# A change to a kernel

A Trainium2 kernel in raw Bass. Each change is traced through the code before it is run; then its result is given, and at the end why.

## The inputs

From the reference program:

~~~python
kernel_name = 'mk_conv_attn_hybrid_d4_conv_nchw128_r4_25f6aa'
~~~

The reference program's inputs, by name, type and shape:

~~~text
x: float32 [16, 32, 16, 16]
L0_conv_w_theta: float32 [4, 32]
L0_conv_w_phi: float32 [4, 32]
L0_conv_w_g: float32 [16, 32]
L0_conv_w_o: float32 [32, 16]
L0_conv_gamma: float32 [1]
L1_conv_gamma: float32 [32]
L1_conv_beta: float32 [32]
L1_conv_W_in: float32 [128, 32]
L1_conv_conv_w: float32 [64, 1, 4]
L1_conv_conv_b: float32 [64]
L1_conv_W_x: float32 [34, 64]
L1_conv_W_dt: float32 [64, 2]
L1_conv_b_dt: float32 [64]
L1_conv_A_log: float32 [64, 16]
L1_conv_D_skip: float32 [64]
L1_conv_W_out: float32 [32, 64]
L1_conv_W_p: float32 [32, 32]
L1_conv_b_p: float32 [32]
L1_conv_s1: float32 [1]
L1_conv_s2: float32 [1]
L2_attn_Wq: float32 [256, 32]
L2_attn_Wk: float32 [256, 32]
L2_attn_Wv: float32 [256, 32]
L2_attn_Wu: float32 [32, 256]
L2_attn_bu: float32 [32]
L2_ffn_router_w: float32 [32, 8]
L2_ffn_router_b: float32 [8]
L2_ffn_expert_w: float32 [8, 32, 32]
L2_ffn_expert_b: float32 [8, 32]
L3_attn_edge_index: int32 [2, 1048576]
L3_attn_edge_values: float32 [1048576]
L3_attn_positions: float32 [65536, 3]
L3_attn_qkv_w: float32 [32, 96]
L3_attn_qkv_b: float32 [96]
L3_attn_proj_w: float32 [32, 32]
L3_attn_proj_b: float32 [32]
L3_attn_gate_w: float32 [4, 1]
L3_attn_gate_b: float32 [4]
L3_ffn_ffn_w1: float32 [33, 19, 32, 128]
L3_ffn_ffn_b1: float32 [33, 19, 128]
L3_ffn_ffn_w2: float32 [33, 19, 128, 32]
L3_ffn_ffn_b2: float32 [33, 19, 32]
L3_ffn_wq: float32 [33, 19, 32, 32]
L3_ffn_wk: float32 [33, 19, 32, 32]
L3_ffn_wv: float32 [33, 19, 32, 32]
L3_ffn_wo: float32 [33, 19, 32, 32]
L3_ffn_attn_mask: bool [33, 19]
L3_ffn_ffn_mask: bool [33, 19]
~~~

## The kernel

This version passes the check below. Parts that the changes do not touch are left out, as marked.

~~~python
from contextlib import ExitStack
import concourse.bass as bass
from concourse import mybir
ALU = mybir.AluOpType
ACT = mybir.ActivationFunctionType
F32 = mybir.dt.float32
BF16 = mybir.dt.bfloat16
I32 = mybir.dt.int32
U32 = mybir.dt.uint32
U8 = mybir.dt.uint8
AX_X = mybir.AxisListType.X
P = 128
C = 32
G = P // C
J = 4
N = 256
NT = J * N
HALF = 512
# ... lines 19 to 21 left out
def hybrid_kernel(nc, a, out):
    with ExitStack() as ctx:
        def sb(name, shape, dt=F32):
            return ctx.enter_context(nc.sbuf_tensor(name, shape, dt))
        def sem(name):
            return ctx.enter_context(nc.semaphore(name))
        ps = ctx.enter_context(nc.psum_tensor("ps", [P, 8, HALF], F32))
        def bank(k, n=1):
            return ps[:, k:k + n, :].rearrange("p a b -> p (a b)")
        ident = sb("ident", [P, P])
# ... lines 32 to 38 left out
        X = sb("X", [P, NT])
        xn = sb("xn", [P, NT])
        sq = sb("sq", [P, NT])
        rstd = sb("rstd", [P, NT])
# ... lines 43 to 64 left out
        S = 16
        PARTS = 3
        BC = PARTS * 2 * S
        w_rows = sb("w_rows", [P, 2, PARTS, 2, S])
        pick_state = sb("pick_state", [BC, S, 2, 64], BF16)
        less_1 = sb("less_1", [BC, 1])
        less_2 = sb("less_2", [BC, 1])
        skip_diag = sb("skip_diag", [P, P])
        late = sb("late", [P, 32 * P])
        parts = late[0:BC, :].bitcast(BF16).rearrange("p (k t) -> p k t", k=2)
        wout_nat = sb("wout_nat", [P, C])
        wout_t = sb("wout_t", [P, C])
        work = sb("work", [P, 23 * NT])
        def area(at, n):
            return work[:, at * NT:(at + n) * NT]
        theta = area(0, 1)
        pool_w = area(1, 1)
        phi_bd = area(2, 1).rearrange("p (j g m) -> p j g m", j=J, g=G)
        gp_bd = area(3, 1).rearrange("p (j g m) -> p j g m", j=J, g=G)
        att = area(4, 2)
        att_t = area(6, 2)
        vb = area(8, 1)
        mx0 = sb("mx0", [P, 32])
        sm0 = sb("sm0", [P, 32])
        rs0 = sb("rs0", [P, 32])
        xi_pad = work[:, 0:16 * 259].rearrange("p (b t) -> p b t", b=B)
        u_act = area(5, 4)
        z_act = area(9, 4)
# ... lines 93 to 99 stand in the diff
        dBu = sb("dBu", [P, 2, NT])
        hst = sb("hst", [P, 2, NT])
        h_buf = [hst[:, 0, :], hst[:, 1, :], area(22, 1)]
        hC = sb("hC", [P, 2, NT])
        b_sb = sb("b_sb", [P, 2, NT])
        bn6 = sb("bn6", [P, J, 6])
        bn2 = sb("bn2", [P, J, 2])
        rs4 = sb("rs4", [P, J])
        H2 = 8
        WT = N // C
        wq2 = sb("wq2", [C, H2, C])
        wk2 = sb("wk2", [C, H2, C])
# ... lines 112 to 124 left out
        vm_buf = [area(12, 1)[:, k * HALF:(k + 1) * HALF] for k in range(2)]
# ... lines 126 to 135 left out
        TT = 2 * J
        lg = area(16, 1)[:, 0 * N:1 * N].rearrange("p (t e) -> p t e", e=E2)
        sel_a = area(16, 1)[:, 1 * N:2 * N].rearrange("p (t e) -> p t e", e=E2)
        sel_b = area(16, 1)[:, 2 * N:3 * N].rearrange("p (t e) -> p t e", e=E2)
        gate = area(16, 1)[:, 3 * N:4 * N].rearrange("p (t e) -> p t e", e=E2)
        top1 = sb("top1", [P, TT * G])
        top2 = sb("top2", [P, TT * G])
        mix = [area(14 + k, 1) for k in range(2)]
        EDGES = a["L3_attn_edge_values"].shape[0]
        EF = EDGES // P
        EC = NT
        NCH = EF // EC
# ... lines 148 to 154 stand in the diff
        SYMBOL = 6
        SPACE = SYMBOL + 1
        PLANES = 4
        e_row = dA[:, :, :].bitcast(I32)
        e_col = dBu[:, :, :].bitcast(I32)
        e_x = hst[:, 0, :].bitcast(I32)
        e_u = hst[:, 1, :]
        e_key = hC[:, 0, :]
        cand = hC[:, 1, 0:SEG]
        k_a = hC[:, 1, SEG:2 * SEG].bitcast(I32)
        k_b = hC[:, 1, 2 * SEG:3 * SEG].bitcast(I32)
        k_key = hC[:, 1, 3 * SEG:4 * SEG].bitcast(I32)
# ... lines 167 to 179 left out
        weight = sb("weight", [P, 1], I32)
# ... lines 181 to 183 left out
        row_hot = [halves(t[:, :, :]).rearrange("p (s r) -> p s r", r=N) for t in (dA, dBu)]
# ... lines 185 to 187 left out
        planes = area(22, 1).rearrange("p (g r) -> p g r", g=G)
        inv_i = hC[:, 1, 0:G * 2 * C].rearrange("p (g c) -> p g c", g=G).bitcast(I32)
        symbols = hC[:, 1, G * 2 * C:G * 2 * C * PLANES].rearrange("p (g k c) -> p g k c", g=G, c=2 * C)
        g_row = dBu[:, 0, 0:GW].bitcast(I32)
        g_col = dBu[:, 1, 0:GW].bitcast(I32)
# ... lines 193 to 220 left out
        k3 = work[:, 6 * NT:6 * NT + J * BL * G * KN].rearrange("p (s g k) -> p s g k", g=G, k=KN)
        q3 = area(2, 4).rearrange("p (s h q) -> p s h q", h=H3, q=C)
        flat2 = lambda t: t[:, :, :].rearrange("p a b -> p (a b)")
        v3 = [flat2(dA), flat2(dBu)]
        vm3 = [flat2(hst), flat2(hC)]
        s3 = [work[:, (14 + 2 * k) * NT:(14 + 2 * k) * NT + G * BL * KN] for k in range(2)]
# ... lines 227 to 242 left out
        p4 = area(8, 1)[:, 0:HALF]
        pt4 = area(9, 1)[:, 0:HALF]
        y4 = area(10, 1)
        w4 = area(11, 1)[:, 0:4 * C].rearrange("p (k c) -> p k c", c=C)
        w1_4 = area(11, 1)[:, HALF:HALF + F]
        w2_4 = area(11, 1)[:, HALF + F:HALF + F + C]
        b1_4 = area(11, 1)[:, HALF + F + C:HALF + F + C + 1]
        b2_4 = area(11, 1)[:, HALF + F + C + 8:HALF + F + C + 9]
# ... lines 251 to 289 left out
        planes_ps = sem("planes_ps")
        planes_sb = sem("planes_sb")
        planes_t = sem("planes_t")
# ... lines 293 to 388 left out
        x2_ps = sem("x2_ps")
        x12 = sem("x12")
        xz_ps = sem("xz_ps")
        xi_used = sem("xi_used")
        z_used = sem("z_used")
        conv0 = sem("conv0")
        conv_done = sem("conv_done")
        u_sb = sem("u_sb")
        dt_ps = sem("dt_ps")
        dt_parts = sem("dt_parts")
        dt_log = sem("dt_log")
        dt_sb = sem("dt_sb")
# ... lines 401 to 411 stand in the diff
        y_ps = sem("y_ps")
        dA_zero = sem("dA_zero")
        dA_sb = sem("dA_sb")
        dbu_done = sem("dbu_done")
        scan_done = sem("scan_done")
        hc_done = sem("hc_done")
        gated = sem("gated")
        mo_ps = sem("mo_ps")
        wp_ps = sem("wp_ps")
        x_new = sem("x_new")
        stored = sem("stored")
        block = ctx.enter_context(nc.Block())
# ... lines 424 to 454 left out
        def load_w2():
            col = lambda v: v.rearrange("(c o) -> c o", o=1)
            for dst, name in ((wq2, "Wq"), (wk2, "Wk"), (wv2, "Wv")):
                yield dst[:, :, :], a["L2_attn_" + name].rearrange("(h e) c -> e h c", e=C)
# ... lines 459 to 493 left out
        def step_weights(at, names, vectors):
            for dst, name in names:
                src = a["L3_ffn_" + name].rearrange("b o x y -> (b o) x y")[bass.ds(at, 1), :, :] \
                    .rearrange("o x y -> (o x) y")
                yield dst, src if src.shape[0] == P else broadcast_rows(src, G)
            for dst, name in vectors:
                src = a["L3_ffn_" + name].rearrange("b o x -> (b o) x")[bass.ds(at, 1), :] \
                    .rearrange("o x -> x o")
                yield dst, src if src.shape[0] == P else broadcast_rows(src, G)
# ... lines 503 to 511 left out
        def hold(eng, s_, value):
            eng.wait_ge(s_, value)
            eng.sem_inc(loop_passed, 1)
        def chained(eng, chain):
            count = [0]
            def link(ins):
                count[0] += 1
                ins.then_inc(chain, 1)
                eng.wait_ge(chain, count[0])
            return link
        def weigh_planes(eng, k, q):
            r = slice(CHUNK * q, CHUNK * (q + 1))
            return eng.tensor_tensor(plane_hot[k],
# ... lines 525 to 532 stand in the diff
                         a["x"].rearrange("(j g) c h w -> (g c) j (h w)", g=G)).then_inc(dma_x, 16)
            def load_edges(first, end):
                for c in range(first, end):
                    if c >= 2:
                        sp.wait_ge(e_used, 2 * (c - 1))
                    for k, dst in ((0, e_row), (1, e_col)):
                        src = a["L3_attn_edge_index"][k, :].rearrange("(p f) -> p f", p=P)
                        sp.dma_start(dst[:, c % 2, :], src[:, c * EC:(c + 1) * EC]).then_inc(dma_e[c % 2], 16)
            load_edges(0, 2)
            sp.wait_ge(zeroed, 2)
            for dst, src in load_w0():
                sp.dma_start(dst, src).then_inc(dma_w0, 16)
            with nc.allow_non_contiguous_dma("small transposed weights"):
                for dst, src in load_w1():
                    sp.dma_start(dst, src).then_inc(dma_w1, 16)
            load_edges(2, NCH)
            sp.wait_ge(w2_zero, 1)
            with nc.allow_non_contiguous_dma("small biases"):
                for dst, src in load_w2():
                    sp.dma_start(dst, src).then_inc(dma_w2, 16)
            sp.wait_ge(w3_zero, 1)
            with nc.allow_non_contiguous_dma("small biases and column slices"):
                for dst, src in load_w3():
                    sp.dma_start(dst, src).then_inc(dma_w3, 16)
            sp.wait_ge(ex_zero, 1)
            for dst, src in load_experts():
                sp.dma_start(dst, src).then_inc(dma_ex, 16)
# ... lines 560 to 565 left out
            with sp.Fori(0, ROUNDS) as outer:
                with sp.If_ne(active, 0):
                    with sp.Fori(0, ROUNDS) as inner:
                        i = outer * ROUNDS + inner
                        with sp.If_ne(active, 0):
# ... lines 571 to 573 left out
                            with nc.allow_non_contiguous_dma("small biases"):
                                with sp.If(attends > 0):
                                    for dst, src in load_attention_step(at):
                                        sp.dma_start(dst, src).then_inc(dma_fa, 16)
                                with sp.Else():
                                    sp.sem_inc(dma_fa, N_STEP)
                                with sp.If(feeds > 0):
                                    for dst, src in load_feeding_step(at):
                                        sp.dma_start(dst, src).then_inc(dma_f, 16)
# ... lines 583 to 591 left out
        def _(pool):
# ... lines 593 to 597 left out
            link(nc.gpsimd.memset(ident[:, :], 0.0))
            link(nc.gpsimd.affine_select(out=ident[:, :], in_=ident[:, :], compare_op=ALU.not_equal,
# ... lines 600 to 617 left out
            for g in range(G):
                r = slice(C * g, C * g + C)
                link(nc.gpsimd.iota(weight[r, :], pattern=[[0, 1]], base=127 + 2 - 16 * SPACE,
# ... lines 621 to 626 left out
            link(nc.gpsimd.tensor_tensor(centerer[:, :], ident[:, :], averager[:, :], ALU.subtract))
            for g in range(G):
                nc.gpsimd.tensor_copy(
                    permuter[:, C * g:C * g + C].rearrange("p (k i) -> p k i", i=8),
                    ident[:, C * g:C * g + C].rearrange("p (i k) -> p k i", k=4))
# ... lines 632 to 639 left out
                                             fill=1.0, base=0, pattern=[[-1, C]], channel_multiplier=1))
            nc.gpsimd.memset(zero_bf[:, :], 0.0).then_inc(consts, 1)
            pool.wait_ge(consts, 2)
            pool.wait_ge(dma_w1, n_w1)
            for k in range(2):
                for part in range(PARTS):
                    for v in range(2):
                        last = nc.gpsimd.tensor_scalar(
                            w_rows[:, k, part, v, :], wx_t[:, 2 + k * S:2 + (k + 1) * S],
                            half_mask[:, 64 * v:64 * v + 1], None, ALU.mult)
            link(last)
            link(nc.gpsimd.memset(less_1[:, :], -1.0))
# ... lines 652 to 657 stand in the diff
            for t in (w_km, r_bd):
                link(nc.gpsimd.memset(t[:, :, :], 0.0))
            nc.gpsimd.tensor_copy(ident_bf[:, :], ident[:, :]).then_inc(w2_zero, 1)
            link(nc.gpsimd.memset(win_mask[:, :], 0.0))
            for h in range(G):
                r = slice(C * h, C * h + C)
                link(nc.gpsimd.affine_select(out=win_mask[r, 0:C], in_=win_mask[r, 0:C], compare_op=ALU.is_gt,
                                             fill=-1e30, base=0, pattern=[[-1, C]], channel_multiplier=1))
                link(nc.gpsimd.affine_select(out=win_mask[r, C:2 * C], in_=win_mask[r, C:2 * C],
                                             compare_op=ALU.is_ge, fill=-1e30, base=0, pattern=[[1, C]],
                                             channel_multiplier=-1))
            pool.wait_ge(bd0_ready, 1)
# ... lines 670 to 692 left out
            def gather(i, done=gathered):
                nc.gpsimd.indirect_dma_start(
                    out=hit[:, i // C, 0, i % C:i % C + 1], out_offset=None,
                    in_=a["L3_attn_edge_values"].rearrange("(e o) -> e o", o=1),
                    in_offset=bass.IndirectOffsetOnAxis(ap=tab_i[:, i:i + 1], axis=0)).then_inc(done, 16)
            for i in range(J * S):
                j, n = i // S, i % S
                if n == 0:
                    pool.wait_ge(dtu_sb, j + 1)
                pool.wait_ge(b_copied, i + 1)
                if i >= 2:
                    pool.wait_ge(scan_done, i - 1)
                nc.gpsimd.tensor_tensor(dBu[:, i % 2, :], dtu[:, j * NT:(j + 1) * NT], b_sb[:, i % 2, :],
# ... lines 706 to 715 stand in the diff
            nc.gpsimd.memset(e_bd, 0.0).then_inc(ex_zero, 1)
            pool.wait_ge(over_sb, 1)
            more = pool.value_load(over_i[0:1, 0:1], min_val=0, max_val=P)
            with pool.If(more > 0):
                pool.wait_ge(gathered, 16 * EARLY)
                with pool.Fori(0, EDGES // (P * GW)) as t:
                    for k, dst in ((0, g_row), (1, g_col)):
                        src = a["L3_attn_edge_index"][k, :].rearrange("(t p f) -> t p f", p=P, f=GW)
                        nc.gpsimd.dma_start(dst, src[bass.ds(t, 1), :, :].rearrange(
                            "o p f -> (o p) f")).then_inc(gen_in, 16)
                    pool.wait_ge(gen_done, t + 1)
                    pool.sem_inc(gen_passed, 1)
                pool.wait_ge(tab_dve, 2)
                for i in range(EARLY):
                    gather(i, gathered_again)
                pool.wait_ge(gathered_again, 16 * EARLY)
            for u in range(16):
                for i in range(EARLY + 2 * u, EARLY + 2 * u + 2):
                    gather(i)
# ... lines 735 to 747 left out
            for h in range(H3):
                for k, dst in ((0, wgt), (1, msk)):
                    nc.gpsimd.dma_start(dst[C * h:C * h + C, :, 0:C],
# ... lines 751 to 755 left out
        def _(act):
            act.wait_ge(proj0, 1)
            nc.scalar.activation(theta, bank(0, 2), ACT.Copy).then_inc(theta_sb, 1)
            act.wait_ge(vb_ps, 1)
            nc.scalar.activation(vb, bank(0, 2), ACT.Copy).then_inc(vb_sb, 1)
# ... lines 761 to 763 left out
            nc.scalar.activation(att_t, bank(0, 4), ACT.Copy).then_inc(attT_sb, 1)
# ... lines 765 to 769 left out
            def inverse_root(dst, src, eps):
                link(nc.scalar.activation(dst, src, ACT.Ln, bias=eps[:, :]))
                return nc.scalar.activation(dst, dst, ACT.Exp, scale=-0.5)
# ... lines 773 to 784 left out
            for i in range(8):
# ... lines 786 to 788 left out
                dst = xi_pad[:, g + 8 * jp:g + 8 * jp + 5:4, 3:259]
                nc.scalar.activation(dst, bank(k).rearrange("p (j n) -> p j n", n=N),
                                     ACT.Copy).then_inc(xi_used, 1)
                act.wait_ge(xz_ps, 2 * i + 2)
                nc.scalar.activation(z_act.rearrange("p (b n) -> p b n", n=N)
                                     [:, g + 8 * jp:g + 8 * jp + 5:4, :],
                                     bank(k + 1).rearrange("p (j n) -> p j n", n=N),
                                     ACT.Silu).then_inc(z_used, 1)
            act.wait_ge(conv0, 1)
            act.wait_ge(xi_used, 8)
            nc.scalar.activation(u_act.rearrange("p (b t) -> p b t", b=B), xi_pad[:, :, 0:N],
                                 ACT.Identity, bias=conv_b[:, :],
                                 scale=conv_w[:, 0:1]).then_inc(conv0, 1)
            for j in range(J):
# ... lines 803 to 816 stand in the diff
                pre = bank(2 * (j % 2), 2)
                nc.scalar.activation(dt_act[:, r], pre, ACT.Abs, bias=b_dt[:, :])
                nc.scalar.activation(dtu[:, r], pre, ACT.Relu, bias=b_dt[:, :]).then_inc(dt_parts, 1)
            act.wait_ge(dt_parts, J)
            link(nc.scalar.activation(dt_act, dt_act, ACT.Exp, scale=-1.0))
# ... lines 822 to 852 stand in the diff
            for g in range(G):
                r = slice(C * g, C * g + C)
                nc.scalar.activation(w_km[r, :, r], bank(6)[r, 0:H2 * C].rearrange("p (h c) -> p h c", c=C),
                                     ACT.Copy, scale=float(C) ** -0.5)
            nc.scalar.activation(w_vu[:, :], bank(7)[:, 0:H2 * C], ACT.Copy).then_inc(w2_sb, 1)
            norm_steps(3, eps5)
            act.wait_ge(normed, 2)
            act.wait_ge(alone_zero, 1)
            for g in range(2):
                r = slice(C * g, C * g + C)
                nc.scalar.activation(alone[r, g, :], xn[r, :], ACT.Copy).then_inc(alone_sb, 1)
            for h in range(H2):
                act.wait_ge(km_ps, h + 1)
                nc.scalar.activation(km[:, :, h, :], bank(2 * (h % 4), 2).rearrange("p (t k) -> p t k", k=C),
                                     ACT.Copy).then_inc(km_sb, 1)
# ... lines 868 to 874 left out
            nc.scalar.activation(gate_t, bank(0, 2)[0:G * E2, :], ACT.Copy).then_inc(gate_copied, 1)
            norm_steps(5, eps5)
            act.wait_ge(dma_w3, n_w3)
            link(nc.scalar.activation(b_qh[:, :], head_scale[:, :], ACT.Copy, scale=b_q3[:, :]))
# ... lines 879 to 889 left out
            for jp in range(2):
# ... lines 891 to 893 left out
                for j in (2 * jp, 2 * jp + 1):
                    act.wait_ge(o3_ps, j + 1)
                    nc.scalar.activation(o3[:, j * N:(j + 1) * N], bank(4 * (j % 2))[:, 0:N],
                                         ACT.Copy).then_inc(o3_sb, 1)
# ... lines 898 to 901 left out
            with act.Fori(0, ROUNDS) as outer:
                with act.If_ne(active, 0):
                    with act.Fori(0, ROUNDS) as inner:
                        i = outer * ROUNDS + inner
                        with act.If_ne(active, 0):
                            attends = act.value_load(ctrl[0:1, 1:2], min_val=0, max_val=1)
                            feeds = act.value_load(ctrl[0:1, 2:3], min_val=0, max_val=1)
                            with act.If(attends > 0):
                                hold(act, attn_pe, ATTN_PE * i + 1)
                                nc.scalar.activation(q4, bank(0, 2), ACT.Copy).then_inc(attn_act, 1)
                                hold(act, attn_pe, ATTN_PE * i + 2)
                                nc.scalar.activation(v4.rearrange("p (g t) -> p g t", g=G), ps[:, 4:8, 0:N],
                                                     ACT.Copy).then_inc(attn_act, 1)
# ... lines 915 to 923 left out
                                nc.scalar.activation(y4, bank(2, 2), ACT.Copy).then_inc(attn_act, 1)
                            with act.Else():
                                act.sem_inc(attn_act, ATTN_ACT)
                            with act.If(feeds > 0):
                                hold(act, dma_f, N_STEP * i + N_STEP)
                                for g in range(G):
                                    hold(act, ffn_pe, FFN_PE * i + g + 1)
                                    nc.scalar.activation(hid[:, g * NT:(g + 1) * NT], bank(2 * g, 2), ACT.Relu,
# ... lines 932 to 937 left out
        def _(dve):
            link = chained(dve, dve_chain)
            V = nc.vector
            EH = HALF
            def edges(first, end):
                for piece in range(first, end):
# ... lines 944 to 959 left out
                    for q in range(EH // SEG):
                        to = 8 * (piece * (EH // SEG) + q)
                        last = V.max(cand[:, to:to + 8], key[:, q * SEG:(q + 1) * SEG])
# ... lines 963 to 970 left out
            for k, dst in ((1, phi_bd), (2, gp_bd)):
                dve.wait_ge(proj0, k + 1)
                link(V.tensor_reduce(pool_w[:, 0:NT // 2],
                                     bank(2 * k, 2).rearrange("p (m b) -> p m b", b=2), AX_X, ALU.max))
                src = pool_w[:, 0:NT // 2].rearrange("p (m a w) -> p m w a", a=2, w=8)
                for g in range(G):
                    r = slice(C * g, C * g + C)
                    last = V.tensor_reduce(
                        dst[r, :, g, :].rearrange("p j (h w) -> p j h w", w=8),
                        pool_w[r, 0:NT // 2].rearrange("p (j h a w) -> p j h w a", j=J, a=2, w=8),
# ... lines 981 to 1010 left out
            def finish_norm(k, dst):
                dve.wait_ge(rstd_sb, k)
                link(V.tensor_tensor(dst, bank(0, 2), rstd[:, :], ALU.mult))
# ... lines 1014 to 1018 left out
            V.tensor_scalar(skip_diag[:, :], ident[:, :], d_skip[:, :], None, ALU.mult).then_inc(skip_sb, 1)
# ... lines 1020 to 1039 left out
            def slot_fields(slots, base, link):
# ... lines 1041 to 1045 left out
                link(V.tensor_scalar(d_ok[:, n], top48[:, n], 0.0, weight[:, :].bitcast(F32), ALU.is_gt,
# ... lines 1047 to 1071 left out
            def planes_to_table(dst, base, link):
                weights = ps[:, 4:8, 0:2 * C]
                shares = ps[:, 4:8, 2 * C:2 * C * PLANES].rearrange("p g (k c) -> p g k c", c=2 * C)
# ... lines 1075 to 1088 left out
                return V.tensor_reduce(dst, number.rearrange("p g c -> p c g"), AX_X, ALU.max)
# ... lines 1090 to 1095 left out
            link(V.tensor_scalar(weight[:, :], weight[:, :], 23, None, ALU.logical_shift_left))
            slot_fields(SLOTS, p_base[:, 0:1], link).then_inc(cols_sb, 1)
            dve.wait_ge(cols_sb, 1)
            for q in range(2):
                hot_rows(q, q).then_inc(rows_sb, 1)
            dve.wait_ge(conv0, 2)
            for j in range(J):
                r = slice(j * NT, (j + 1) * NT)
                uj = u_act[:, r].rearrange("p (b t) -> p b t", t=N)
                for k in range(1, 4):
                    ins = V.scalar_tensor_tensor(uj, xi_pad[:, 4 * j:4 * j + 4, k:k + N],
                                                 conv_w[:, k:k + 1], uj, ALU.mult, ALU.add)
                    if k < 3:
                        link(ins)
# ... lines 1110 to 1148 stand in the diff
                dve.wait_ge(y_ps, S * (j + 1))
                V.tensor_tensor(z_act[:, r], z_act[:, r], bank(6, 2), ALU.mult).then_inc(gated, 1)
            state_scan(0)
            for i in range(J * S):
                j, n = i // S, i % S
                k = i % 2
                if i + 1 < J * S:
                    state_scan(i + 1)
                dve.wait_ge(scan_done, i + 1)
                dve.wait_ge(c_ps, i + 1)
                if i >= 2:
                    dve.wait_ge(y_ps, i - 1)
# ... lines 1161 to 1171 stand in the diff
            dve.wait_ge(mo_ps, 1)
            link(V.scalar_tensor_tensor(xn[:, :], x1[:, :], s1[:, :], bank(0, 2), ALU.mult, ALU.add))
            V.scalar_tensor_tensor(xn[:, :], x2[:, :], s2[:, :], xn[:, :], ALU.mult,
                                   ALU.add).then_inc(norm_in, 1)
            finish_norm(2, xn[:, :])
            V.tensor_scalar(xn[:, :], xn[:, :], ln_g[:, :], ln_b[:, :], ALU.mult, ALU.add).then_inc(normed, 1)
            dve.wait_ge(wp_ps, 1)
            V.scalar_tensor_tensor(X[:, :], bank(4, 2), b_p[:, :], X[:, :], ALU.add,
                                   ALU.add).then_inc(x_new, 1)
            more = dve.value_load(over_i[0:1, 0:1], min_val=0, max_val=P)
            with dve.If(more > 0):
                flink = chained(dve, gen_frame)
                dve.wait_ge(gathered, 16 * EARLY)
                flink(V.memset(tab[:, :], 0.0))
                GEN = 44
                with dve.Fori(0, EDGES // (P * GW)) as t:
# ... lines 1188 to 1209 left out
                    V.tensor_copy(planes, ps[:, 4:8, 0:N]).then_inc(gen_sb, 1)
# ... lines 1211 to 1336 left out
            def block_scores(j):
# ... lines 1338 to 1341 left out
                V.tensor_tensor(two(s3[k]), ps[:, 4 * k:4 * k + 4, 0:2 * G * KN],
# ... lines 1343 to 1404 left out
            def counted(chain, base, done):
                def link_(ins):
                    done[0] += 1
                    ins.then_inc(chain, 1)
                    hold(dve, chain, base + done[0])
# ... lines 1410 to 1413 left out
            with dve.Fori(0, ROUNDS) as outer:
                with dve.If_ne(active, 0):
                    with dve.Fori(0, ROUNDS) as inner:
                        i = outer * ROUNDS + inner
                        with dve.If_ne(active, 0):
# ... lines 1419 to 1421 left out
                            with dve.If(attends > 0):
                                done = [0]
                                alink = counted(attn_chain, ATTN_LINKS * i, done)
# ... lines 1425 to 1444 left out
                                assert done[0] + 1 == ATTN_LINKS
# ... lines 1446 to 1448 left out
                            done = [1]
                            slink = counted(step_chain, (FIND + 1) * i, done)
# ... lines 1451 to 1458 left out
                            assert done[0] == FIND + 1, done[0]
# ... lines 1460 to 1463 left out
        def _(pe):
            T = nc.tensor
            def keep_warm(count, k):
                for _ in range(count):
                    T.matmul(bank(k), zero_bf[:, :], mask_bf[:, :, :].rearrange("p i t -> p (i t)"),
                             start=True, stop=True, skip_group_check=True)
            def both_halves(k, weight, src):
                for h in range(2):
                    last = T.matmul(bank(k + h), weight, src[:, h * HALF:(h + 1) * HALF],
# ... lines 1473 to 1497 left out
            for j in range(J):
                for h in range(2):
                    for q in range(2):
                        at = (2 * j + h) * N + q * P
                        last = T.transpose(bank(j)[:, q * N + h * P:q * N + h * P + P], att[:, at:at + P],
                                           ident[:, :])
# ... lines 1504 to 1512 left out
            def channel_norm(k, src):
                pe.wait_ge(norm_in, k)
                both_halves(0, centerer[:, :], src).then_inc(centred, 1)
# ... lines 1516 to 1525 left out
            for i in range(8):
# ... lines 1527 to 1532 left out
                for part in range(2):
                    for v, src in ((0, x1), (1, x2)):
                        last = T.matmul(bank(k + part)[64 * v:64 * v + 64, :],
                                        win_t[r, 64 * part:64 * part + 64],
                                        src[r, jp * HALF:(jp + 1) * HALF], start=True, stop=True)
                    last.then_inc(xz_ps, 1)
            def clear_planes():
                for g in range(G):
                    r = slice(C * g, C * g + C)
                    last = T.matmul(bank(4 + g)[:, 0:2 * P], zero_bf[r, :],
                                    zero_bf[r, :].unsqueeze(1).to_broadcast([C, 2, P]), start=True,
                                    stop=False, skip_group_check=True)
                return last
            def put_chunk(k, ends):
                for s_ in range(CHUNK):
                    for g in range(G):
                        r = slice(C * g, C * g + C)
                        last = T.matmul(bank(4 + g)[:, 0:N], plane_hot[k][r, s_, :, :].rearrange("p k c -> p (k c)"),
                                        row_hot[k][r, s_, :], start=False, stop=(ends and s_ == CHUNK - 1),
                                        skip_group_check=True)
                return last
            def turn_planes():
                for g in range(G):
                    for h in range(2):
                        last = T.transpose(
                            bank(4 + g)[:, 0:2 * P].rearrange("p (k h c) -> p k h c", h=2, c=C)[:, :, h, :],
                            planes[:, g, h * P:(h + 1) * P], ident[:, :])
                return last
            pe.wait_ge(xi_used, 8)
            pe.wait_ge(z_used, 8)
            pe.wait_ge(consts, 2)
            clear_planes()
            pe.wait_ge(cols_sb, 1)
            T.matmul(bank(4)[0:1, HALF - 1:HALF], over[:, 0:1], one_col[:, :], start=True, stop=True,
                     skip_group_check=True)
            def take_chunk(q):
                pe.wait_ge(rows_sb, q + 1)
# ... lines 1570 to 1599 stand in the diff
                                    start=True, stop=True)
                return last
            def add_state(i):
                j, n = i // S, i % S
                if i == 0:
                    pe.wait_ge(tab_dve, 1)
                if n == 0:
                    if j > 0:
                        pe.wait_ge(gated, j)
                    for h in range(2):
                        T.matmul(bank(6 + h), skip_diag[:, :],
                                 u_act[:, j * NT + h * HALF:j * NT + (h + 1) * HALF], start=True, stop=False)
                pe.wait_ge(hc_done, i + 1)
                for h in range(2):
                    last = T.matmul(bank(6 + h), ident[:, :], hC[:, i % 2, h * HALF:(h + 1) * HALF],
                                    start=False, stop=(n == S - 1))
                last.then_inc(y_ps, 1)
            AHEAD = 3
            for i in range(-AHEAD, J * S):
                j, n = i // S, i % S
                if i + AHEAD < J * S:
                    if i + AHEAD > 0:
                        pe.wait_ge(b_copied, i + AHEAD)
                    spread(0, i + AHEAD, 0).then_inc(b_ps, 1)
                if i < 0:
                    continue
                if i >= 1:
                    pe.wait_ge(hc_done, i)
# ... lines 1628 to 1638 stand in the diff
                j, g = b // G, b % G
                last = T.matmul(bank(j // 2)[C * g:C * g + C, N * (j % 2):N * (j % 2) + N], wout_t[:, :],
                                z_act[:, b * N:(b + 1) * N], start=True, stop=True)
            last.then_inc(mo_ps, 1)
            channel_norm(2, xn)
            pe.wait_ge(dma_w2, n_w2)
            pe.wait_ge(wu_ready, 1)
            for h in range(H2):
                for g in range(G):
                    r = slice(C * g, C * g + C)
                    T.matmul(bank(6)[r, C * h:C * h + C], wk2[:, h, :], wq2[:, h, :], start=True, stop=True)
                    last = T.matmul(bank(7)[r, C * h:C * h + C], wv2[:, h, :], wu_t[:, C * h:C * h + C],
# ... lines 1651 to 1663 left out
            with pe.If(more > 0):
                pe.wait_ge(w2_sb, 1)
                with pe.Fori(0, EDGES // (P * GW)) as t:
# ... lines 1667 to 1671 left out
                    turn_planes().then_inc(gen_t, 1)
# ... lines 1673 to 1684 left out
            for k in range(2):
                T.matmul(bank(6 + k), zero_bf[:, :], mask_bf[:, :, :].rearrange("p i t -> p (i t)"),
                         start=True, stop=False, skip_group_check=True)
            def unit(u):
                return u // 4, u // 2 % 2, u % 2
            def unit_scores(u):
# ... lines 1691 to 1694 left out
                for d in range(2):
# ... lines 1696 to 1698 left out
                    T.matmul(sb_, ident_bf[:, :], mask_bf[:, :, :].rearrange("p i t -> p (i t)"),
                             start=True, stop=False, skip_group_check=True)
                    for m in range(WT):
                        width = 2 * C if m < WT - 1 else C
                        q0 = j * N + m * C
                        last = T.matmul(sb_[:, 2 * C * m + C:2 * C * m + C + width],
                                        km[:, j * WT + m, 4 * hg:4 * hg + 4, :].rearrange("p h k -> p (h k)"),
                                        alone[:, g, q0:q0 + width],
                                        start=False, stop=(m == WT - 1), skip_group_check=True)
# ... lines 1708 to 1710 left out
                T.matmul(bank(4 + k), w_vu[:, 4 * hg * C:4 * (hg + 1) * C],
                         alone[:, g, jp * HALF:(jp + 1) * HALF], start=True, stop=True).then_inc(v2_ps, 1)
            def unit_output(u):
# ... lines 1714 to 1718 left out
                for d in range(2):
                    for m in range(WT):
                        width = 2 * C if m < WT - 1 else C
                        q0 = d * N + m * C
                        p0 = d * HALF + 2 * C * m + C
                        last = T.matmul(bank(6 + jp)[r, q0:q0 + width],
                                        vm_buf[k][:, d * N + m * C:d * N + m * C + C],
                                        pt_buf[k][:, p0:p0 + width], start=False,
                                        stop=(u == 15 and m == WT - 1), skip_group_check=True)
# ... lines 1728 to 1745 left out
            def combine(t):
# ... lines 1747 to 1749 left out
                for e in range(E2):
                    last = T.matmul(o, mix[t % 2][:, P * e:P * e + P], ident[:, :], start=False,
                                    stop=(e == E2 - 1))
                last.then_inc(y2_part, 1)
            for t in range(TT):
# ... lines 1755 to 1758 left out
                for k in range(2):
                    o = bank(4 + 2 * (t % 2) + k)
                    last = T.matmul(o, xn[:, t * P:t * P + P], ebd[:, k * HALF:(k + 1) * HALF], start=True,
                                    stop=True)
                last.then_inc(ex_ps, 1)
                if t == 1:
                    pe.wait_ge(gate_sb, 1)
                    for q in range(TT):
                        last = T.transpose(bank(q // 4)[0:G * E2, P * (q % 4):P * (q % 4) + P],
                                           gate[:, G * q:G * q + G, :].rearrange("p g e -> p (g e)"), ident[:, :])
# ... lines 1769 to 1778 left out
            for jp in range(2):
# ... lines 1780 to 1782 left out
                for g in range(G):
                    last = T.matmul(bank(4 * jp + g), w_v3[C * g:C * g + C, :, :].rearrange("p h c -> p (h c)"),
                                    xn[C * g:C * g + C, jp * HALF:(jp + 1) * HALF], start=True, stop=True)
# ... lines 1786 to 1821 left out
            def per_batch(k, weight, src):
                for g in range(G):
                    r = slice(C * g, C * g + C)
                    for h in range(2):
                        last = T.matmul(bank(k + h)[r, :], weight[r, :], src[r, h * HALF:(h + 1) * HALF],
# ... lines 1827 to 1831 left out
            with pe.Fori(0, ROUNDS) as outer:
                with pe.If_ne(active, 0):
                    with pe.Fori(0, ROUNDS) as inner:
                        i = outer * ROUNDS + inner
                        with pe.If_ne(active, 0):
                            attends = pe.value_load(ctrl[0:1, 1:2], min_val=0, max_val=1)
                            feeds = pe.value_load(ctrl[0:1, 2:3], min_val=0, max_val=1)
                            with pe.If(attends > 0):
# ... lines 1840 to 1850 left out
                                for b in range(B):
# ... lines 1852 to 1859 left out
                                    for kh in range(2):
                                        for qh in range(2):
                                            last = T.transpose(bank(1)[:, kh * N + qh * P:kh * N + qh * P + P],
                                                               p4[:, qh * N + kh * P:qh * N + kh * P + P],
                                                               ident[:, :])
# ... lines 1865 to 1876 left out
                            with pe.If(feeds > 0):
# ... lines 1878 to 1880 left out
                                for g in range(G):
                                    r = slice(C * g, C * g + C)
                                    for h in range(2):
                                        last = T.matmul(bank(2 * g + h), w1_4[r, :], h4[r, h * HALF:(h + 1) * HALF],
                                                        start=True, stop=True)
                                    last.then_inc(ffn_pe, 1)
                                for g in range(G):
                                    hold(pe, ffn_act, G * i + g + 1)
                                    for h in range(2):
                                        last = T.matmul(bank(h)[C * g:C * g + C, :], w2_4,
                                                        hid[:, g * NT + h * HALF:g * NT + (h + 1) * HALF],
# ... lines 1892 to 1926 left out
~~~

## The check

Each version is built for the chip and then run in the instruction-level simulator with its race detector on. The run must end, and the outputs must be finite and agree with the reference within bounds. A version can fail by a data race, a semaphore race, a deadlock, NaN or inf, wrong values, a read of memory that it has not written, or a refusal by the build. The simulator fills memory that was never written with NaN and refuses most reads of bytes that still belong to an earlier tile.

## Change 1, to the kernel above

~~~diff
--- before.py
+++ after.py
@@ -93,7 +93,7 @@
         dt_act = area(13, 4)
         dtu = area(17, 4)
         rounded = [area(21, 1)[0:BC, k * HALF:(k + 1) * HALF].bitcast(BF16) for k in range(2)]
-        rest = [area(k, 1)[0:BC, :] for k in range(2)]
+        minus = sb("minus", [BC, 2, BC], BF16)
         x1 = sb("x1", [P, NT])
         x2 = sb("x2", [P, NT])
         dA = sb("dA", [P, 2, NT])
@@ -148,7 +148,6 @@
         SEG = 256
         SLOTS = 48
         CELLS = N * C
-        UNDER_SCAN = 16
         EARLY = 32
         CHUNK = 16
         GW = CHUNK
@@ -401,11 +400,8 @@
         dtu_sb = sem("dtu_sb")
         w_rows_sb = sem("w_rows_sb")
         skip_sb = sem("skip_sb")
-        compact_ps = sem("compact_ps")
-        round_1 = sem("round_1")
-        rest_1 = sem("rest_1")
-        round_2 = sem("round_2")
-        parts_sb = sem("parts_sb")
+        part_ps = [sem(f"part_ps{k}") for k in range(2)]
+        part_round = [sem(f"part_round{k}") for k in range(2)]
         b_ps = sem("b_ps")
         b_copied = sem("b_copied")
         c_ps = sem("c_ps")
@@ -525,8 +521,8 @@
                                      col_hot[:, r, :].unsqueeze(2).to_broadcast([P, CHUNK, PLANES, C]),
                                      weighed[:, r, :].unsqueeze(3).to_broadcast([P, CHUNK, PLANES, C]),
                                      ALU.mult)
-        SPLIT = (1, 8)
-        ROUND_1, REST_1, ROUND_2, REST_2 = 3, 2, 6, 5
+        dA_ps = bank(4, 2)
+        part_bank = [ps[0:BC, 2 * k:2 * k + 2, :].rearrange("p a b -> p (a b)") for k in range(2)]
         @block.sync
         def _(sp):
             sp.dma_start(X[:, :].rearrange("p (j n) -> p j n", j=J),
@@ -652,6 +648,8 @@
             link(nc.gpsimd.memset(less_1[0:C, :], 0.0))
             link(nc.gpsimd.memset(less_2[:, :], 0.0))
             link(nc.gpsimd.memset(less_2[2 * C:3 * C, :], -1.0))
+            for k, less in ((0, less_1), (1, less_2)):
+                nc.gpsimd.tensor_scalar(minus[:, k, :], ident[0:BC, 0:BC], less[:, :], None, ALU.mult)
             nc.gpsimd.tensor_copy(pick_state[:, :, :, :],
                                   diag[0:BC, :].rearrange("p (v n) -> p n v", v=2).unsqueeze(3)
                                   .to_broadcast([BC, S, 2, 64])).then_inc(w_rows_sb, 1)
@@ -706,10 +704,8 @@
                                         ALU.mult).then_inc(dbu_done, 1)
                 if i == 1:
                     pool.wait_ge(tab_dve, 1)
-                if i % 4 == 1:
-                    gather(i // 4)
-            for i in range(UNDER_SCAN, EARLY):
-                gather(i)
+                if i % 2 == 1:
+                    gather(i // 2)
             pool.wait_ge(x_new, 2)
             nc.gpsimd.memset(alone, 0.0).then_inc(alone_zero, 1)
             nc.gpsimd.memset(eb_bd, 0.0)
@@ -803,14 +799,6 @@
                 act.wait_ge(conv_done, j + 1)
                 r = slice(j * NT, (j + 1) * NT)
                 nc.scalar.activation(u_act[:, r], u_act[:, r], ACT.Silu).then_inc(u_sb, 1)
-            def round_part(c, src, done):
-                nc.scalar.activation(rounded[c % 2], src, ACT.Copy).then_inc(done, 1)
-            for k in range(2):
-                act.wait_ge(compact_ps, k + 1)
-                round_part(k, ps[0:BC, 2 * k:2 * k + 2, :].rearrange("p a b -> p (a b)"), round_1)
-            for k in range(2):
-                act.wait_ge(rest_1, k + 1)
-                round_part(k, rest[k], round_2)
             for j in range(J):
                 r = slice(j * NT, (j + 1) * NT)
                 act.wait_ge(dt_ps, j + 1)
@@ -822,31 +810,32 @@
             for j in range(J):
                 r = slice(j * NT, (j + 1) * NT)
                 nc.scalar.activation(dt_act[:, r], dt_act[:, r], ACT.Ln, bias=1.0).then_inc(dt_log, 1)
-            for i in range(J * S):
-                j, n = i // S, i % S
+            for j in range(1, J):
+                for r in range(PARTS):
+                    act.wait_ge(part_ps[0], PARTS * j + r + 1)
+                    dst = rounded[0] if r < PARTS - 1 else parts[:, 0, j * NT:(j + 1) * NT]
+                    nc.scalar.activation(dst, part_bank[0], ACT.Copy).then_inc(part_round[0], 1)
+            def copy_b(i):
                 act.wait_ge(b_ps, i + 1)
                 if i >= 2:
                     act.wait_ge(dbu_done, i - 1)
                 nc.scalar.activation(b_sb[:, i % 2, :], bank(0, 2), ACT.Copy).then_inc(b_copied, 1)
-                if i >= 2:
-                    act.wait_ge(scan_done, i - 1)
+            copy_b(0)
+            copy_b(1)
+            for i in range(J * S):
+                j, n = i // S, i % S
                 if i == 0:
                     act.wait_ge(dA_zero, 1)
+                else:
+                    act.wait_ge(scan_done, i)
                 if n == 0:
                     act.wait_ge(dt_sb, j + 1)
                 src = dt_act[:, j * NT:(j + 1) * NT].rearrange("p (b t) -> p b t", t=N)
-                dst = dA[:, i % 2, :].rearrange("p (b t) -> p b t", t=N)
+                dst = dA_ps.rearrange("p (b t) -> p b t", t=N)
                 nc.scalar.activation(dst[:, :, 1:], src[:, :, 1:], ACT.Exp,
                                      scale=a_neg[:, n:n + 1]).then_inc(dA_sb, 1)
-                for k in range(2):
-                    c = 2 * (j + 1) + k
-                    if j < J - 1 and n == SPLIT[k] + ROUND_1:
-                        act.wait_ge(compact_ps, c + 1)
-                        act.wait_ge(parts_sb, c - 1)
-                        round_part(c, ps[0:BC, 4:6, :].rearrange("p a b -> p (a b)"), round_1)
-                    if j < J - 1 and n == SPLIT[k] + ROUND_2:
-                        act.wait_ge(rest_1, c + 1)
-                        round_part(c, rest[k], round_2)
+                if i + 2 < J * S:
+                    copy_b(i + 2)
             norm_steps(2, eps5)
             act.wait_ge(w2_ps, 1)
             act.wait_ge(w2_zero, 1)
@@ -1110,39 +1099,38 @@
                 ins.then_inc(conv_done, 1)
             dve.wait_ge(hot_used, 1)
             hot_rows(0, 2).then_inc(rows_sb, 1)
-            def take_off_1(c, src):
-                dve.wait_ge(round_1, c + 1)
-                V.scalar_tensor_tensor(rest[c % 2], rounded[c % 2], less_1[:, :], src, ALU.mult,
-                                       ALU.add).then_inc(rest_1, 1)
-            def take_off_2(c):
-                dve.wait_ge(round_2, c + 1)
-                j = c // 2
-                V.scalar_tensor_tensor(parts[:, c % 2, j * NT:(j + 1) * NT], rounded[c % 2], less_2[:, :],
-                                       rest[c % 2], ALU.mult, ALU.add).then_inc(parts_sb, 1)
-            for k in range(2):
-                take_off_1(k, ps[0:BC, 2 * k:2 * k + 2, :].rearrange("p a b -> p (a b)"))
-            for k in range(2):
-                take_off_2(k)
+            def round_part(k, j, r):
+                dve.wait_ge(part_ps[k], PARTS * j + r + 1)
+                dst = rounded[k] if r < PARTS - 1 else parts[:, k, j * NT:(j + 1) * NT]
+                V.tensor_copy(dst, part_bank[k]).then_inc(part_round[k], 1)
+            for r in range(PARTS):
+                for k in range(2):
+                    round_part(k, 0, r)
+            dve.wait_ge(planes_ps, 1)
+            V.tensor_copy(planes, ps[:, 4:8, 0:N]).then_inc(planes_sb, 1)
             for j in range(J):
+                if j > 0:
+                    for r in range(PARTS - 1):
+                        round_part(1, j, r)
                 r = slice(j * NT, (j + 1) * NT)
                 dve.wait_ge(dt_log, j + 1)
                 V.tensor_tensor(dt_act[:, r], dt_act[:, r], dtu[:, r], ALU.add).then_inc(dt_sb, 1)
                 dve.wait_ge(dt_sb, j + 1)
                 V.tensor_tensor(dtu[:, r], dt_act[:, r], u_act[:, r], ALU.mult).then_inc(dtu_sb, 1)
-            dve.wait_ge(planes_ps, 1)
-            V.tensor_copy(planes, ps[:, 4:8, 0:N]).then_inc(planes_sb, 1)
+                if j > 0:
+                    round_part(1, j, PARTS - 1)
             dve.wait_ge(planes_t, 1)
             V.tensor_copy(over_i[:, :], bank(4)[0:1, HALF - 1:HALF]).then_inc(over_sb, 1)
             link(planes_to_table(tab[:, :], g_base[:, 0, :], link))
             table_indices(link).then_inc(tab_dve, 1)
-            V.memset(dA[:, :, 0:NT:N], 0.0).then_inc(dA_zero, 1)
+            V.memset(dA_ps[:, 0:NT:N], 0.0).then_inc(dA_zero, 1)
             def state_scan(i):
                 k = i % 2
                 dve.wait_ge(dbu_done, i + 1)
                 dve.wait_ge(dA_sb, i + 1)
                 if i >= 3:
                     dve.wait_ge(hc_done, i - 2)
-                V.tensor_tensor_scan(h_buf[i % 3], dA[:, k, :], dBu[:, k, :], 0.0, ALU.mult,
+                V.tensor_tensor_scan(h_buf[i % 3], dA_ps, dBu[:, k, :], 0.0, ALU.mult,
                                      ALU.add).then_inc(scan_done, 1)
             def gate_group(j):
                 r = slice(j * NT, (j + 1) * NT)
@@ -1161,11 +1149,6 @@
                 V.tensor_tensor(hC[:, k, :], h_buf[i % 3], bank(2, 2), ALU.mult).then_inc(hc_done, 1)
                 if n == 0 and j > 0:
                     gate_group(j - 1)
-                for q in range(2):
-                    if j < J - 1 and n == SPLIT[q] + REST_1:
-                        take_off_1(2 * (j + 1) + q, ps[0:BC, 4:6, :].rearrange("p a b -> p (a b)"))
-                    if j < J - 1 and n == SPLIT[q] + REST_2:
-                        take_off_2(2 * (j + 1) + q)
             gate_group(J - 1)
             dve.wait_ge(dma_w2, n_w2)
             V.transpose(wu_t[:, :], wu_nat[:, :]).then_inc(wu_ready, 1)
@@ -1570,30 +1553,38 @@
                 pe.wait_ge(hot_sb, q + 1)
                 ends = q == SLOTS // CHUNK - 1
                 put_chunk(q % 2, ends).then_inc(planes_ps if ends else hot_used, 1)
-            def compact(k, j, to):
+            def compact(k, j, r):
+                src = u_act[:, j * NT:(j + 1) * NT]
+                weight = w_rows[:, k, :, :, :].rearrange("p a v n -> p (a v n)")
+                if r > 0:
+                    src, weight = rounded[k], minus[:, r - 1, :]
+                    pe.wait_ge(part_round[k], PARTS * j + r)
+                elif j > 0:
+                    pe.wait_ge(part_round[k], PARTS * j)
                 for h in range(2):
-                    last = T.matmul(bank(to + h)[0:BC, :],
-                                    w_rows[:, k, :, :, :].rearrange("p a v n -> p (a v n)"),
-                                    u_act[:, j * NT + h * HALF:j * NT + (h + 1) * HALF], start=True, stop=True)
-                last.then_inc(compact_ps, 1)
+                    last = T.matmul(bank(2 * k + h)[0:BC, :], weight, src[:, h * HALF:(h + 1) * HALF],
+                                    start=r == 0, stop=r == PARTS - 1, skip_group_check=True)
+                last.then_inc(part_ps[k], 1)
             for q in range(SLOTS // CHUNK - 1):
                 take_chunk(q)
-            pe.wait_ge(u_sb, J)
-            for k in range(2):
-                compact(k, 0, 2 * k)
             for j in range(J):
-                if j < 2:
-                    pe.wait_ge(rest_1, j + 1)
-                else:
+                pe.wait_ge(u_sb, j + 1)
+                if j >= 2:
                     pe.wait_ge(dt_parts, j - 1)
                 both_halves(2 * (j % 2), w_dt[:, :], u_act[:, j * NT:(j + 1) * NT]).then_inc(dt_ps, 1)
+            pe.wait_ge(dt_parts, J)
             take_chunk(SLOTS // CHUNK - 1)
-            pe.wait_ge(planes_sb, 1)
-            turn_planes().then_inc(planes_t, 1)
-            pe.wait_ge(dt_parts, J)
+            for j in range(J):
+                for r in range(PARTS):
+                    for k in range(2):
+                        compact(k, j, r)
+                if j == 0:
+                    pe.wait_ge(planes_sb, 1)
+                    turn_planes().then_inc(planes_t, 1)
             def spread(k, i, to):
                 j, n = i // S, i % S
-                pe.wait_ge(parts_sb, 2 * j + k + 1)
+                if i == 0:
+                    pe.wait_ge(part_round[k], PARTS * J)
                 for h in range(2):
                     last = T.matmul(bank(to + h), pick_state[:, n, :, :].rearrange("p v i -> p (v i)"),
                                     parts[:, k, j * NT + h * HALF:j * NT + (h + 1) * HALF],
@@ -1628,11 +1619,6 @@
                 spread(1, i, 2).then_inc(c_ps, 1)
                 if i >= 1:
                     add_state(i - 1)
-                for k in range(2):
-                    if j < J - 1 and n == SPLIT[k]:
-                        if j + k > 0:
-                            pe.wait_ge(rest_1, 2 * (j + 1) + k)
-                        compact(k, j + 1, 4)
             add_state(J * S - 1)
             pe.wait_ge(gated, J)
             for b in range(B):
~~~

### Trace

1. Hunks in order.
   - `rest` (areas 0, 1) goes; `minus` [96,2,96] BF16 comes, 384 bytes per partition.
   - `UNDER_SCAN` goes. Five semaphores go; `part_ps[2]` and `part_round[2]` come.
   - `SPLIT` constants go; `dA_ps = bank(4, 2)` and `part_bank[k]` (banks 2k, 2k+1) come.
   - Pool builds `minus`; one gather is issued at every odd scan trip.
   - ACT: early rounding goes, k=0 rounding for j=1..3 comes; `copy_b` runs two ahead; Exp writes PSUM.
   - DVE: plain copies round the parts; the planes copy moves up; the zero columns and the scan operand move to `dA_ps`.
   - PE: `compact` becomes a three-matmul accumulation, all before the scan; the dt matmuls move first.

2. Does `minus` hold the right numbers? `less_1` is -1 with 0 on partitions 0..31; `less_2` is 0 with -1 on 64..95. Times the identity, r=1 subtracts the rounded value from parts 1 and 2, r=2 from part 2 only. `w_rows` flattens as (a v n), 32 columns per part, so the blocks match. PSUM goes from full, full, full to full, rest1, rest1, then full, rest1, rest2. The last copy rounds all three, the same three terms as `take_off_1/2` made.

3. Who orders `minus` before PE? Both builds read less scalars whose memsets are linked, and the `pick_state` copy that increments `w_rows_sb` follows on Pool. Each Pool core takes instructions in order, and that increment needs all eight cores. What orders PE behind it is in left-out lines; PE already reads `w_rows` and `pick_state` under the same publication. No printed removed wait names `w_rows_sb`, and the old first `compact` read `w_rows` ahead of any `rest_1` or `parts_sb` wait.

4. dt matmuls: j=0 uses banks 0,1 after `u_sb` 1; j=1 banks 2,3; j=2 banks 0,1 after `dt_parts` 1; j=3 after `dt_parts` 2. `dt_parts` is on the second of ACT's two reads, and ACT is FIFO. `xi_used` 8 and `z_used` 8 close the earlier readers. `pe.wait_ge(dt_parts, J)` stands before the first compact into banks 0..3.

5. Compact trips. j=0,r=0: no wait, `start=True`, `part_ps[k]`=1. DVE copies to `rounded[k]`, `part_round[k]`=1. r=1 waits 1; the next copy waits `part_ps` 2, so the matmul has finished reading `rounded` before it is overwritten. r=2 waits 2, and copy 3 writes `parts`. j=1,r=0 waits 3. Last, j=3,r=2 waits 11 and the copy gives 12. The `start=True` clear covers that bank only, and each bank has one group. The Trainium skill's PSUM page says that the hardware allows a synchronised read of a partial sum within a group; here every compact matmul also carries `skip_group_check=True`, and every read here sits between `part_ps` and `part_round`.

6. Can two engines' increments of `part_round[0]` race? DVE makes 1..3. PE waits 3 before `compact(0,1,0)`, whose `part_ps[0]`=4 lets ACT make the fourth. ACT makes 4..12 alone, each behind its own matmul. `part_round[1]` is DVE only. The chain also orders DVE's last write of `rounded[0]` before ACT's first.

7. Deadlock before the scan? DVE does six copies, then waits `planes_ps`; PE issued `take_chunk(2)` before compact, so it arrives. PE waits `planes_sb` after j=0 compacts, which need only those six copies. For j=1, DVE waits `dt_log`, then `part_ps[1]` 4; PE reaches it after `compact(0,1,0)`. `compact(0,1,1)` needs ACT's 4, which sits after Ln, and ACT needs nothing of DVE there. DVE's r=0,1 copies, adds, then r=2 match PE's order. The chain runs through j=3.

8. Legality. `minus` (96x96) and `rounded[k]` (96x1024, cut at 512) are both BF16 and start at partition 0; `w_rows` and `u_act` are both fp32. The scan takes one PSUM input (`dA_ps`) and one SBUF input, within the one-PSUM-input rule. ACT and DVE write `dA_ps` as fp32. `bank(4,2)` is two whole banks and a 255-element run stays inside one.

9. Banks 4 and 5. DVE reads the turned planes there, then clears columns 0, 256, 512, 768; it comes after `planes_t`, with `planes_to_table` linked. ACT waits `dA_zero` before Exp 0, and `scan_done` i before Exp i. The scan waits `dA_sb` i+1. So ACT's write and DVE's read alternate strictly. PE in the scan writes banks 0,1 (b), 2,3 (c), 6,7 (y); the old compact into bank 4 is gone. Bank 6 still starts after `tab_dve`, so planes readers are done. `wp` uses bank 4 only after `gated`, past all scans.

10. Does a two-ahead `copy_b` with a single `dA_ps` lock up? ACT: copies 0, 1; Exp 0; copy 2 needs `b_ps` 3 and `dbu_done` 1. PE issues b spreads 0,1,2 before trip 0, needing `b_copied` 2 at most. Trip 0 wants `b_copied` 3, which copy 2 gives, and then issues c 0. DVE: scan 0, then scan 1 needs `dA_sb` 2, needing `scan_done` 1, already met. Then hC 0 needs `c_ps` 1. Middle trip i=20: PE wants `b_copied` 23, copy 22, after Exp 20, needing `scan_done` 20; scan 19 needs `hc_done` 17, reached with c from PE trip 17. Copy 22 needs `dbu_done` 21, and Pool needs `b_copied` 21 and `scan_done` 19. All point backwards. Last: `copy_b` stops at 63, and PE's b spreads also.

11. Does copy i overwrite `b_sb` early? It waits `dbu_done` i-1, that is, product i-2, the same slot. PE's b spread into banks 0,1 waits for the previous copy. `spread` waits 12 on each `part_round` at i=0, covering every `parts` column and the last readers of banks 0..3.

12. Gathers: odd i from 1 to 63 give indices 0..31, equal to `EARLY`; later gathers start at 32. Index 0 follows the `tab_dve` wait. The placement of `hit` is left out; the old code already wrote columns 0..15 of that block under the scan, and columns 16..31 are their neighbours.

13. Reuse. `rounded` is area 21, outside `dtu` (17..20) and `dt_act` (13..16), and is now first written later than before. `planes` in area 22 is also `h_buf[2]`; scan 2 comes after `planes_t`. `dA` loses its scan use, and `row_hot[0]` is read before `planes_ps`. A full space sum cannot be formed; the growth is 384 bytes.

14. The riskiest access is ACT's Exp into the single PSUM pair that DVE scans; `act.wait_ge(scan_done, i)` closes it. Next is the shared `part_round[0]`, closed by PE's wait at 3. No printed line leaves a fault, so the forecast is a pass, with the remaining doubt on left-out waits and space.

Verdict before the run: it passes the check (chance of passing: 83 in 100).

### Result

The version passed the check. It also gave the right result on a Trainium2 chip.

## Why change 1 passed

A near version deadlocked:

~~~text
DeadlockException: Deadlock detected!
simulate(): machine quiescent with 65 timeline(s) still parked — deadlock:
  core 0 I-1184: parked on SemWait { wait: SyncWait { sync_type: semaphore, id: 234, ant_name: Some("part_ps0"), wait_mode: sem_ge_imm, wait_value: Some(4), wait_reg: None }, receive_overhead_ns: 8 }
  core 0 I-206: parked on SemWait { wait: SyncWait { sync_type: semaphore, id: 158, ant_name: Some("ex_zero"), wait_mode: sem_ge_imm, wait_value: Some(1), wait_reg: None }, receive_overhead_ns: 0 }
[cut]
~~~

From that version to this one:

~~~diff
--- before.py
+++ after.py
@@ -1107,4 +1107,6 @@
                 for k in range(2):
                     round_part(k, 0, r)
+            dve.wait_ge(planes_ps, 1)
+            V.tensor_copy(planes, ps[:, 4:8, 0:N]).then_inc(planes_sb, 1)
             for j in range(J):
                 if j > 0:
@@ -1118,6 +1120,4 @@
                 if j > 0:
                     round_part(1, j, PARTS - 1)
-            dve.wait_ge(planes_ps, 1)
-            V.tensor_copy(planes, ps[:, 4:8, 0:N]).then_inc(planes_sb, 1)
             dve.wait_ge(planes_t, 1)
             V.tensor_copy(over_i[:, :], bank(4)[0:1, HALF - 1:HALF]).then_inc(over_sb, 1)
~~~

The easiest place to break is the ring between `part_ps` and `planes_sb`. PE issues the six j = 0 compacts, then `pe.wait_ge(planes_sb, 1)` and `turn_planes()`, and only then `compact(k, 1, r)`. DVE must therefore raise `planes_sb` before it waits for any j = 1 part. Here it does: `V.tensor_copy(planes, ps[:, 4:8, 0:N]).then_inc(planes_sb, 1)` follows the six j = 0 `round_part` calls. Its own wait, `planes_ps`, is met, because `take_chunk(SLOTS // CHUNK - 1)` precedes every compact on PE.

The near version had that copy after the `for j` loop. DVE would then reach `round_part(1, 1, 0)` and need `part_ps[1]` at 4, while PE stood at `planes_sb`. The message shows `part_ps0` parked at 4, which is `PARTS * j + r + 1` for j = 1, r = 0. That is ACT's first copy, starved by the same stopped PE: DVE waits on `part_ps[0]` only up to 3. The DVE and PE waits are not in the uncut lines; `ex_zero` is likely downstream.

The rule comes from the code: each engine meets its waits in program order, so the two orders must agree. The other new risk, one `dA_ps` for Exp and scan, is closed by `act.wait_ge(scan_done, i)` and `dve.wait_ge(dA_sb, i + 1)`.

The trace in hindsight. Step 7 decided it: it placed `planes_sb` between the j = 0 and j = 1 compacts. Three details are false.

Step 7, "DVE waits `dt_log`, then `part_ps[1]` 4": for j = 1 the code waits `part_ps[1]` at 4 and 5 first, then `dt_log` at 2. Also in step 7, "need only those six copies": the j = 0 compacts wait for four, r = 0 and 1 for each k.

Step 10, "reached with c from PE trip 17": `hc_done` 17 is product 16, needing `c_ps` 17, issued in trip 16.

None alters the conclusion. Step 3 (PE's order behind `w_rows_sb`), step 12 (`hit`) and the space total in step 13 rested on left-out lines; the passing runs settle that no failure came from them in those runs.

To carry over. When a change interleaves a rounding loop across engines with a one-time PSUM copy, list each engine's waits in program order and check that the copy another engine waits for comes before the first loop trip that needs that engine's later work.
